# A change to a kernel

A Trainium2 kernel in raw Bass. Each change is traced through the code before it is run; then its result is given, and at the end why.

## The inputs

From the reference program:

~~~python
kernel_name = 'mk_vit_tower_cls_d1_tok_img768_r4_4e0fca'
~~~

The reference program's inputs, by name, type and shape:

~~~text
x: float32 [64, 224, 224, 3]
cls_tok: float32 [1, 1, 192]
L0_tok_W: float32 [192, 768]
L0_tok_b: float32 [192]
L0_tok_cls_token: float32 [1, 1, 192]
L0_tok_pos_embed: float32 [1, 197, 192]
L0_attn_W_attn: float32 [192, 576]
L0_attn_b_attn: float32 [576]
L0_attn_W_proj: float32 [192, 192]
L0_attn_b_proj: float32 [192]
L0_ffn_phi: float32 [64, 16, 192]
L0_ffn_ln_g: float32 [64, 192]
L0_ffn_ln_b: float32 [64, 192]
L0_ffn_w1: float32 [64, 192, 384]
L0_ffn_b1: float32 [64, 384]
L0_ffn_w2: float32 [64, 384, 192]
L0_ffn_b2: float32 [64, 192]
~~~

## The kernel

This version passes the check below. Parts that the changes do not touch are left out, as marked.

~~~python
from contextlib import ExitStack
import concourse.bass as bass
from concourse import mybir
F32 = mybir.dt.float32
F32R = mybir.dt.float32r
ALU = mybir.AluOpType
ACT = mybir.ActivationFunctionType
AX = mybir.AxisListType
def vit_tower(
    nc: bass.Bass,
    x: bass.AP,
    cls_tok: bass.AP,
    W: bass.AP,
    b: bass.AP,
    cls_token: bass.AP,
    pos_embed: bass.AP,
    W_attn: bass.AP,
    b_attn: bass.AP,
    W_proj: bass.AP,
    b_proj: bass.AP,
    phi: bass.AP,
    ln_g: bass.AP,
    ln_b: bass.AP,
    w1: bass.AP,
    b1: bass.AP,
    w2: bass.AP,
    b2: bass.AP,
    out: bass.AP,
):
    B, IMG, _, CH = x.shape
    EMB, PD = W.shape
    PATCH = 16
    SIDE = IMG // PATCH
    NPATCH = SIDE * SIDE
    TOK = NPATCH + 2
    TT = TOK // 2
    TE = TT + TT % 2
    HP = NPATCH // 2
    HI = SIDE // 2
    PX = PATCH * CH
    HEADS = 12
    WIN = 6
    HS = EMB // HEADS
    HG = 4
    GROUPS = HEADS // HG
    FC = 96
    NX, NPX, _ = phi.shape
    SLOTS = NX * NPX
    SJ = SLOTS // 128
    HID = w1.shape[2]
    HC = HID // 128
    ROWS = B * NPX
    RJ = ROWS // 128
    KC = PD // 128
    CAUS = 3 * TT
    SCALE = float(HS) ** -0.5
    NEG = -1.0e30
    EPS = 1e-5
    EPS_NORM = 1e-6
    assert TOK == 2 * TT and EMB == 2 * FC and SJ * 16 == 128 and RJ == 8 and B % 2 == 0 and NX % 2 == 0
    ctx = ExitStack()
    with ctx:
        def sb(name, shape, dtype=F32):
            return ctx.enter_context(nc.sbuf_tensor(name, shape, dtype))
        def sbp(phase, name, shape, dtype=F32):
            return phase.enter_context(nc.sbuf_tensor(name, shape, dtype))
        def sem(name):
            return ctx.enter_context(nc.semaphore(name))
        def wait_past(eng, signal, value):
            if not (isinstance(value, int) and value <= 0):
                eng.wait_ge(signal, value)
        ctx.enter_context(nc.allow_non_contiguous_dma(reason="small biases, transposed once"))
        xs_d = nc.dram_tensor("xs_scratch", (NX, B, NPX, EMB), F32, kind="Internal").ap()
        ys_d = nc.dram_tensor("ys_scratch", (NX, B, NPX, EMB), F32, kind="Internal").ap()
        ct_d = nc.dram_tensor("combine_scratch", (B, 128, SJ * TOK), F32, kind="Internal").ap()
        h2_d = nc.dram_tensor("residual_scratch", (B, TT, 2 * EMB), F32, kind="Internal").ap()
        ps = ctx.enter_context(nc.psum_tensor("ps", [128, 8, 512], F32))
# ... lines 78 to 80 left out
        WT = sb("WT", [128, KC, EMB])
# ... lines 82 to 111 left out
        S = sbp(phase_a, "S", [TT, HEADS, CAUS])
        mx = sbp(phase_a, "mx", [TT, 2, HEADS])
        PT = sbp(phase_a, "PT", [TT, 3, HEADS, TT])
# ... lines 115 to 124 left out
        LT = sbp(phase_a, "LT", [128, SJ, TOK])
# ... lines 126 to 131 left out
        CT = sbp(phase_a, "CT", [128, SJ, TOK])
        E = sbp(phase_a, "E", [TT, 2, SLOTS])
        rz = sbp(phase_a, "rz", [128, SJ])
        xs = sbp(phase_a, "xs", [128, SJ, EMB])
        DMA_LOADS = sem("setup_loaded")
# ... lines 137 to 164 left out
        N_LOADS = 0
        with nc.Block() as blk:
# ... lines 167 to 181 left out
            N_LOADS = len(loads)
            @blk.sync
            def _(sp):
                sp.wait_ge(s_memset, 1)
                for dst, src in loads:
                    sp.dma_start(dst, src).then_inc(DMA_LOADS, 16)
# ... lines 188 to 206 left out
            def _(dve):
# ... lines 208 to 210 left out
                dve.memset(vaug[:, :, HEADS:, :], 0.0)
                dve.memset(xn2[:, :, :], 1.0)
                dve.memset(xn1T[FC:FC + 1, 0, :], 1.0)
                dve.wait_ge(s_ident, 1)
                dve.tensor_reduce(parity2, ident[:, :].rearrange("p (a c) -> p c a", c=2), AX.X,
                                  ALU.add).then_inc(s_par2, 1)
                dve.tensor_reduce(row_rest, ident[:, :].rearrange("p (s u r) -> p s u r", s=4, u=2)[:, :, 1, :],
                                  AX.XY, ALU.add).then_inc(s_par2, 1)
                dve.wait_ge(s_par2, 2)
                dve.tensor_scalar(minus_rest[:, :], row_rest, -1.0, None, ALU.mult)
                dve.tensor_copy(parity.rearrange("p (a c) -> p a c", c=2),
                                parity2.unsqueeze(1).broadcast_to([128, 64, 2])).then_inc(s_par, 1)
                dve.wait_ge(DMA_LOADS, 16 * N_LOADS)
                for hh in range(2):
                    dve.tensor_copy(wre[:, hh, :].rearrange("p (a b c) -> p a b c", a=PATCH, b=PATCH),
                                    wraw[:, hh, :].rearrange("p (c a b) -> p a b c", a=PATCH, b=PATCH)
                                    ).then_inc(s_reorder, 1)
                for hh in range(2):
                    for qk in range(2):
                        for u in range(2):
                            parts = FC + 1 - hh
                            dve.tensor_scalar(wqk[0:parts, hh, qk, :, u * HS:(u + 1) * HS],
                                              watt[0:parts, hh, qk * EMB:(qk + 1) * EMB].rearrange(
                                                  "p (n r) -> p n r", r=HS),
                                              -1.0 if (qk, u) == (0, 1) else 1.0, None, ALU.mult)
                dve.tensor_tensor(posb[:, :, :], posb[:, :, :], posadd, ALU.add).then_inc(s_posb, 1)
                dve.tensor_tensor(phisq, phin, phin, ALU.mult).then_inc(s_phisq, 1)
                dve.wait_ge(s_phisum, 1)
                dve.tensor_scalar(phirs, ps[:, 0:4, 0:2 * EMB].rearrange("p k (j d) -> p k j d", j=2),
                                  EPS_NORM, None, ALU.add).then_inc(s_phieps, 1)
                dve.wait_ge(s_phipow, 1)
                dve.reciprocal(phihalf, phihalf).then_inc(s_newton, 1)
                dve.wait_ge(s_newton, 1)
                dve.tensor_tensor(phisq, phihalf, phihalf, ALU.mult).then_inc(s_newton, 1)
                dve.wait_ge(s_newton, 2)
                dve.scalar_tensor_tensor(out=phisq, in0=phisq, scalar=-0.5, in1=phirs, op0=ALU.mult,
                                         op1=ALU.mult).then_inc(s_newton, 1)
                dve.wait_ge(s_newton, 3)
                dve.scalar_tensor_tensor(out=phihalf, in0=phisq, scalar=1.5, in1=phihalf, op0=ALU.add,
                                         op1=ALU.mult).then_inc(s_newton, 1)
                dve.wait_ge(s_newton, 4)
                dve.tensor_tensor(phin, phin, phihalf, ALU.mult).then_inc(s_phin, 1)
                dve.wait_ge(s_sT, 1)
                dve.tensor_copy(WT[:, :, :], ps[:, 4:7, 0:2 * EMB].rearrange("p k (c e) -> p k c e", c=2)
                                ).then_inc(s_sE, 1)
                dve.wait_ge(s_sT, 2)
                dve.tensor_copy(gT[:, :, :], ps[0:FC, 7, 0:2 * NX].rearrange("p (c n) -> p c n", c=2))
                dve.tensor_copy(bT[:, :, :], ps[0:FC, 7, 2 * NX:4 * NX].rearrange("p (c n) -> p c n", c=2))
                dve.tensor_copy(b1T[:, :, :], ps[:, 7, 4 * NX:7 * NX].rearrange("p (c n) -> p c n", c=HC)
                                ).then_inc(s_sE, 1)
                dve.wait_ge(s_sT, 3)
                dve.tensor_copy(phiT[:, :, :, :], ps[0:FC, 0:4, :].rearrange("p k n -> p (k n)")
                                ).then_inc(s_sE, 1)
            @blk.scalar
            def _(act):
                act.wait_ge(s_phieps, 1)
                act.activation(phihalf, phirs, ACT.Sqrt).then_inc(s_phipow, 1)
            @blk.tensor
            def _(pe):
                pe.wait_ge(DMA_LOADS, 16 * N_LOADS)
                pe.wait_ge(s_ident, 1)
                pe.wait_ge(s_reorder, 2)
                for k in range(KC):
                    for hh in range(2):
                        mm = pe.transpose(ps[:, 4 + k // 2, (k % 2) * EMB + hh * FC:(k % 2) * EMB + (hh + 1) * FC],
                                          wre[:, hh, k * 128:(k + 1) * 128], ident[0:FC, 0:FC])
                mm.then_inc(s_sT, 1)
                for n, (src, parts, width) in enumerate(
                        [(graw[:, 0:FC], FC, 0), (graw[:, FC:], FC, 0), (braw[:, 0:FC], FC, 0), (braw[:, FC:], FC, 0)]
                        + [(b1raw[:, c * 128:(c + 1) * 128], 128, 0) for c in range(HC)]):
                    mm = pe.transpose(ps[0:parts, 7, n * NX:(n + 1) * NX], src, ident[0:NX, 0:NX])
                mm.then_inc(s_sT, 1)
                pe.wait_ge(s_par, 1)
                pe.wait_ge(s_phisq, 1)
                for k in range(4):
                    mm = pe.matmul(ps[:, k, 0:2 * EMB], parity, phisq[:, 2 * k:2 * k + 2, :],
                                   start=True, stop=True)
                mm.then_inc(s_phisum, 1)
                pe.wait_ge(s_phin, 1)
                pe.wait_ge(s_phieps, 1)
                for hh in range(2):
                    for j in range(SJ):
                        k = hh * SJ + j
                        mm = pe.transpose(ps[0:FC, k // 4, (k % 4) * 128:(k % 4 + 1) * 128],
                                          phin[:, j, hh * FC:(hh + 1) * FC], ident[:, :])
                mm.then_inc(s_sT, 1)
        x_loaded = sem("x_loaded")
        xT_ready = sem("xT_ready")
        xT_copied = sem("xT_copied")
        Z_ready = sem("Z_ready")
        h_ready = sem("h_ready")
        hb_ready = sem("hb_ready")
        st1_ready = sem("st1_ready")
        mv1_ready = sem("mv1_ready")
        ve1_ready = sem("ve1_ready")
        rs1_ready = sem("rs1_ready")
        xn1_ready = sem("xn1_ready")
        xn1T_ready = sem("xn1T_ready")
        xn1T_copied = sem("xn1T_copied")
        qk_ready = sem("qk_ready")
        q_high_ready = sem("q_high_ready")
        q_split = sem("q_split")
        k_high_ready = sem("k_high_ready")
        k_split = sem("k_split")
        v_ready = sem("v_ready")
        v_copied = sem("v_copied")
        S_ready = sem("S_ready")
        S_masked = sem("S_masked")
        mx_ready = sem("mx_ready")
        S_shifted = sem("S_shifted")
        P_ready = sem("P_ready")
        PT_ready = sem("PT_ready")
        PT_copied = sem("PT_copied")
        O_ready = sem("O_ready")
        rden_ready = sem("rden_ready")
        on_ready = sem("on_ready")
        onT_ready = sem("onT_ready")
        onT_copied = sem("onT_copied")
        proj_ready = sem("proj_ready")
        h2_ready = sem("h2_ready")
        h2_stored = sem("h2_stored")
        st2_ready = sem("st2_ready")
        mv2_ready = sem("mv2_ready")
        ve2_ready = sem("ve2_ready")
        rs2_ready = sem("rs2_ready")
        xn2_ready = sem("xn2_ready")
        xn2T_ready = sem("xn2T_ready")
        xn2T_copied = sem("xn2T_copied")
        LT_ready = sem("LT_ready")
        LT_copied = sem("LT_copied")
        smax_ready = sem("smax_ready")
        tpart_ready = sem("tpart_ready")
        tpartT_ready = sem("tpartT_ready")
        tmax_ready = sem("tmax_ready")
        tdiag_ready = sem("tdiag_ready")
        tbc_ready = sem("tbc_ready")
        tbc_copied = sem("tbc_copied")
        U_ready = sem("U_ready")
        CT_ready = sem("CT_ready")
        CT_stored = sem("CT_stored")
        Td_ready = sem("Td_ready")
        TdT_ready = sem("TdT_ready")
        E_ready = sem("E_ready")
        Xs_ready = sem("Xs_ready")
        rz_ready = sem("rz_ready")
        xs_ready = sem("xs_ready")
        xs_stored = sem("xs_stored")
        def seg(bank, width=TOK):
            return ps[:, bank, 0:2 * width].rearrange("p (c t) -> p c t", c=2)
        def head_keys(dst, g):
            return dst[32 * g:32 * (g + 1), :, g, :]
        class pe_att:
            @staticmethod
            def patches(pe, i):
                pe.wait_ge(x_loaded, (i + 1) * (16 * SIDE))
                wait_past(pe, E_ready, 2 * i - 3)
                for k in range(KC):
                    for t in range(2):
                        mm = pe.transpose(ps[:, 3 + k // 2, (k % 2) * NPATCH + t * HP:(k % 2) * NPATCH + (t + 1) * HP],
                                          xin[:, t, k * 128:(k + 1) * 128], ident[0:HP, 0:HP])
                mm.then_inc(xT_ready, 1)
            @staticmethod
            def embed(pe, i):
                pe.wait_ge(xT_copied, i + 1)
                wait_past(pe, S_masked, i * GROUPS * 2)
                for t in range(2):
                    for k in range(KC):
                        mm = pe.matmul(ps[0:TT, 0, t * EMB:(t + 1) * EMB], xT[:, k, t * TT:(t + 1) * TT],
                                       WT[:, k, :], start=(k == 0), stop=(k == KC - 1))
                mm.then_inc(Z_ready, 1)
            @staticmethod
            def turn(pe, i, src, bank, ready, done):
                pe.wait_ge(ready, i + 1)
                for t in range(2):
                    for c in range(2):
                        mm = pe.transpose(ps[0:FC, bank, c * TOK + t * TT:c * TOK + (t + 1) * TT],
                                          src[:, t, c * FC:(c + 1) * FC], ident[0:TT, 0:TT])
                mm.then_inc(done, 1)
            @staticmethod
            def qk(pe, i, j):
                if j == 0:
                    pe.wait_ge(xn1T_copied, i + 1)
                for qk in range(2):
                    for c in range(2):
                        n = FC + 1 - c
                        mm = pe.matmul(ps[:, j, qk * TOK:(qk + 1) * TOK], wqk[0:n, c, qk, HG * j:HG * (j + 1), :],
                                       xn1T[0:n, c, :], start=(c == 0), stop=(c == 1))
                if j == GROUPS - 1:
                    mm.then_inc(qk_ready, 1)
            @staticmethod
            def v(pe, i):
                wait_past(pe, h2_ready, i)
                for t in range(2):
                    for c in range(2):
                        n = FC + 1 - c
                        mm = pe.matmul(ps[0:TT, 4, t * EMB:(t + 1) * EMB], xn1T[0:n, c, t * TT:(t + 1) * TT],
                                       watt[0:n, c, 2 * EMB:3 * EMB], start=(c == 0), stop=(c == 1))
                mm.then_inc(v_ready, 1)
            @staticmethod
            def scores(pe, i, j):
                if j == 0:
                    pe.wait_ge(q_split, i + 1)
                    pe.wait_ge(k_split, i + 1)
                else:
                    pe.wait_ge(S_masked, (i * GROUPS + j) * 2)
                for k, keys in enumerate((k_high, k_rest)):
                    pe.matmul(ps[0:TT, 0, 0:HG * TE], qT[:, j, 0:TT], keys[:, j, :, 0:TE],
                              start=(k == 0), stop=(k == 1))
                for k, keys in enumerate((k_high, k_rest)):
                    for g in range(0, HG, 2):
                        mm = pe.matmul(ps[0:TT, 1 + g // 2, :].rearrange("p (g t) -> p g t", g=2)[:, :, 0:TOK],
                                       qT[:, j, TT:TOK], keys[:, j, g:g + 2, :], start=(k == 0), stop=(k == 1))
                mm.then_inc(S_ready, 1)
            @staticmethod
            def probs_turn(pe, i, j, embedded):
                pe.wait_ge(P_ready, i * GROUPS + j + 1)
                if j == 0:
                    pe.wait_ge(xT_copied, embedded)
                elif j == 1:
                    pe.wait_ge(PT_copied, i * GROUPS + 1)
                else:
                    pe.wait_ge(h_ready, embedded)
                    pe.wait_ge(S_masked, (i + 1) * GROUPS * 2)
                for c in range(3):
                    for g in range(HG):
                        mm = pe.transpose(ps[0:TT, (3, 3, 0)[j] + c, g * TT:(g + 1) * TT],
                                          S[:, HG * j + g, c * TT:(c + 1) * TT], ident[0:TT, 0:TT])
                mm.then_inc(PT_ready, 1)
            @staticmethod
            def weigh(pe, i, part):
                pe.wait_ge(PT_copied, i * GROUPS + 2 + part)
                pe.wait_ge(v_copied, i + 1)
                W1 = HS + 1
                for n in (range(2 * HG), range(2 * HG, HEADS))[part]:
                    for t in range(2):
                        o = ps[0:TT, 3 + t, n * W1:(n + WIN) * W1]
                        for kt in range(t + 1):
                            mm = pe.matmul(o, PT[:, t + kt, n, :], vaug[:, kt, n:n + WIN, :],
                                           start=(kt == 0), stop=(kt == t))
                if part == 1:
                    mm.then_inc(O_ready, 1)
            @staticmethod
            def proj(pe, i):
                pe.wait_ge(onT_copied, i + 1)
                for t in range(2):
                    for c in range(2):
                        mm = pe.matmul(ps[0:TT, 4, t * EMB:(t + 1) * EMB], onT[:, c, t * TT:(t + 1) * TT],
                                       wproj[:, c, :], start=(c == 0), stop=(c == 1))
                mm.then_inc(proj_ready, 1)
        class act_att:
            @staticmethod
            def patches(act, i):
                act.wait_ge(xT_ready, i + 1)
                wait_past(act, Z_ready, i)
                for k in range(3):
                    cp = act.activation(xT[:, 2 * k:2 * k + 2, 2:TOK], seg(3 + k, NPATCH), ACT.Copy)
                cp.then_inc(xT_copied, 1)
            @staticmethod
            def turn(act, i, dst, bank, ready, done, free=None):
                act.wait_ge(ready, i + 1)
                if free is not None:
                    wait_past(act, free, i)
                act.activation(dst[0:FC, :, :], ps[0:FC, bank, 0:2 * TOK].rearrange("p (c t) -> p c t", c=2),
                               ACT.Copy).then_inc(done, 1)
            @staticmethod
            def qk(act, i):
                act.wait_ge(qk_ready, i + 1)
                wait_past(act, S_ready, i * GROUPS)
                act.activation(q_high[:, :, :], ps[:, 0:GROUPS, 0:TOK], ACT.Copy).then_inc(q_high_ready, 1)
                for g in range(HG):
                    act.activation(head_keys(k_high, g), ps[32 * g:32 * (g + 1), 0:GROUPS, TOK:2 * TOK],
                                   ACT.Copy).then_inc(k_high_ready, 1)
            @staticmethod
            def v(act, i):
                act.wait_ge(v_ready, i + 1)
                wait_past(act, O_ready, i)
                act.activation(vaug[:, :, 0:HEADS, 0:HS],
                               ps[0:TT, 4, 0:2 * EMB].rearrange("p (t n r) -> p t n r", t=2, r=HS),
                               ACT.Copy).then_inc(v_copied, 1)
            @staticmethod
            def probs(act, i, j):
                act.wait_ge(S_shifted, i * GROUPS + j + 1)
                s = S[:, HG * j:HG * (j + 1), :]
                act.activation(s, s, ACT.Exp).then_inc(P_ready, 1)
            @staticmethod
            def probs_turn(act, i, j):
                act.wait_ge(PT_ready, i * GROUPS + j + 1)
                if j == 0:
                    wait_past(act, O_ready, i)
                act.activation(PT[:, :, HG * j:HG * (j + 1), :].rearrange("p c g t -> p c (g t)"),
                               ps[0:TT, (3, 3, 0)[j]:(6, 6, 3)[j], 0:HG * TT],
                               ACT.Copy).then_inc(PT_copied, 1)
        def layernorm_stats(dve, i, src, st, mv, src_ready, st_ready, mv_ready):
            dve.wait_ge(src_ready, i + 1)
            for t in range(2):
                s_ = dve.bn_stats(st[:, t, :], src[:, t, :])
            s_.then_inc(st_ready, 1)
            dve.wait_ge(st_ready, i + 1)
            dve.memset(spare[:, :], 0.0)
            for t in range(2):
                s_ = dve.bn_aggr(mv[:, t, :], st[:, t, :])
            s_.then_inc(mv_ready, 1)
        class dve_att:
            @staticmethod
            def embed(dve, i):
                dve.wait_ge(Z_ready, i + 1)
                wait_past(dve, hb_ready, i)
                dve.tensor_tensor(h[:, :, :], ps[0:TT, 0, 0:2 * EMB].rearrange("p (t e) -> p t e", t=2),
                                  posb[:, :, :], ALU.add).then_inc(h_ready, 1)
                layernorm_stats(dve, i, h, st1, mv1, h_ready, st1_ready, mv1_ready)
            @staticmethod
            def norm1(dve, i):
                dve.wait_ge(rs1_ready, i + 1)
                wait_past(dve, xn1T_ready, i)
                for t in range(2):
                    s_ = dve.tensor_scalar(xn1[:, t, :], h[:, t, :], mv1[:, t, 0:1], rs1[:, t:t + 1],
                                           ALU.subtract, ALU.mult)
                s_.then_inc(xn1_ready, 1)
            @staticmethod
            def k(dve, i):
                wait_past(dve, S_ready, i * GROUPS)
                for g in range(HG):
                    dve.wait_ge(k_high_ready, i * HG + g + 1)
                    sp_ = dve.tensor_tensor(head_keys(k_rest, g),
                                            ps[32 * g:32 * (g + 1), 0:GROUPS, TOK:2 * TOK],
                                            head_keys(k_high, g), ALU.subtract)
                sp_.then_inc(k_split, 1)
                dve.wait_ge(q_high_ready, i + 1)
                dve.scalar_tensor_tensor(out=qT[:, :, :], in0=ps[:, 0:GROUPS, 0:TOK],
                                         scalar=minus_rest[:, 0:1], in1=q_high[:, :, :],
                                         op0=ALU.mult, op1=ALU.add).then_inc(q_split, 1)
# ... lines 542 to 567 left out
            @staticmethod
            def weigh(dve, i):
                dve.wait_ge(O_ready, i + 1)
                o = ps[0:TT, 3:5, 0:HEADS * (HS + 1)].rearrange("p t (n r) -> p t n r", n=HEADS)
                dve.reciprocal(rden[:, :, :], o[:, :, :, HS]).then_inc(rden_ready, 1)
                dve.wait_ge(rden_ready, i + 1)
                wait_past(dve, onT_ready, i)
                for t in range(2):
                    m = dve.tensor_tensor(on[:, t, :].rearrange("p (n r) -> p n r", r=HS), o[:, t, :, 0:HS],
                                          rden[:, t, :].unsqueeze(2).broadcast_to([TT, HEADS, HS]), ALU.mult)
                m.then_inc(on_ready, 1)
            @staticmethod
            def resid(dve, i):
                dve.wait_ge(proj_ready, i + 1)
                dve.wait_ge(hb_ready, i + 1)
                wait_past(dve, h2_stored, i * 16)
                dve.tensor_tensor(h2[:, :, :], ps[0:TT, 4, 0:2 * EMB].rearrange("p (t e) -> p t e", t=2),
                                  hb[:, :, :], ALU.add).then_inc(h2_ready, 1)
                layernorm_stats(dve, i, h2, st2, mv2, h2_ready, st2_ready, mv2_ready)
            @staticmethod
            def norm2(dve, i):
                dve.wait_ge(rs2_ready, i + 1)
                wait_past(dve, Xs_ready, i * 4)
                for t in range(2):
                    s_ = dve.tensor_scalar(xn2[:, t, 0:EMB], h2[:, t, :], mv2[:, t, 0:1], rs2[:, t:t + 1],
                                           ALU.subtract, ALU.mult)
                s_.then_inc(xn2_ready, 1)
        def pool_rstd(pool, i, mv, ve, rs, mv_ready, ve_ready, rs_ready, reader):
            pool.wait_ge(mv_ready, i + 1)
            pool.tensor_tensor(ve[:, :], mv[:, :, 1], eps_ln[0:TT, 0:2], ALU.add).then_inc(ve_ready, 1)
            pool.wait_ge(ve_ready, i + 1)
            wait_past(pool, reader, i)
            pool.tensor_tensor(rs[:, :], ve[:, :], minus_half[0:TT, 0:2], ALU.pow).then_inc(rs_ready, 1)
        class pe_moe:
            @staticmethod
            def logits(pe, i, k, v_images):
                if k == 0:
                    pe.wait_ge(xn2T_copied, i + 1)
                    wait_past(pe, tbc_copied, i)
                if k == 1:
                    wait_past(pe, xs_ready, i * 4)
                if k == 3:
                    pe.wait_ge(v_copied, v_images)
                for j in (2 * k, 2 * k + 1):
                    for c in range(2):
                        mm = pe.matmul(ps[:, (5, 6, 7, 4)[k], (j % 2) * TOK:(j % 2 + 1) * TOK], phiT[:, c, j, :],
                                       xn2T[:, c, :], start=(c == 0), stop=(c == 1))
                mm.then_inc(LT_ready, 1)
            @staticmethod
            def tokmax_turn(pe, i):
                pe.wait_ge(tpart_ready, i + 1)
                for t in range(2):
                    mm = pe.transpose(ps[0:TT, 5, t * 128:(t + 1) * 128], tok_part[:, t * TT:(t + 1) * TT],
                                      ident[:, :])
                mm.then_inc(tpartT_ready, 1)
            @staticmethod
            def tokmax_spread(pe, i):
                pe.wait_ge(tdiag_ready, i + 1)
                for t in range(2):
                    mm = pe.matmul(ps[:, 5, 256 + t * TT:256 + (t + 1) * TT], ones[:, :], tok_diag[:, t, :],
                                   start=True, stop=True)
                mm.then_inc(tbc_ready, 1)
            @staticmethod
            def shifted_turn(pe, i):
                pe.wait_ge(Td_ready, 2 * (i + 1))
                pe.wait_ge(LT_copied, (i + 1) * 4)
                for t in range(2):
                    for j in range(SJ):
                        mm = pe.transpose(ps[0:TT, 4 + 2 * t + j // 4, (j % 4) * 128:(j % 4 + 1) * 128],
                                          Td[:, j, t * TT:(t + 1) * TT], ident[:, :])
                mm.then_inc(TdT_ready, 1)
            @staticmethod
            def dispatch(pe, i, k):
                if k == 0:
                    pe.wait_ge(E_ready, 2 * (i + 1))
                if k >= 2:
                    pe.wait_ge(xs_ready, i * 4 + k - 1)
                for j in (2 * k, 2 * k + 1):
                    for t in range(2):
                        mm = pe.matmul(ps[:, 6 + k % 2, (j % 2) * (EMB + 1):(j % 2 + 1) * (EMB + 1)],
                                       E[:, t, j * 128:(j + 1) * 128], xn2[:, t, :],
                                       start=(t == 0), stop=(t == 1))
                mm.then_inc(Xs_ready, 1)
        class act_moe:
            @staticmethod
            def logits(act, i, k):
                act.wait_ge(LT_ready, i * 4 + k + 1)
                if k == 0:
                    wait_past(act, U_ready, i)
                    wait_past(act, tpart_ready, i)
                act.activation(LT[:, 2 * k:2 * k + 2, :], seg((5, 6, 7, 4)[k]), ACT.Copy).then_inc(LT_copied, 1)
            @staticmethod
            def spread(act, i):
                act.wait_ge(tbc_ready, i + 1)
                wait_past(act, U_ready, i)
                act.activation(tok_bc[:, :], ps[:, 5, 256:256 + TOK], ACT.Copy).then_inc(tbc_copied, 1)
            @staticmethod
            def combine(act, i):
                act.wait_ge(U_ready, i + 1)
                act.activation(CT[:, :, :], CT[:, :, :], ACT.Exp).then_inc(CT_ready, 1)
            @staticmethod
            def dispatch(act, i):
                act.wait_ge(TdT_ready, i + 1)
                wait_past(act, Xs_ready, i * 4)
                for t in range(2):
                    act.activation(E[:, t, :], ps[0:TT, 4 + 2 * t:6 + 2 * t, :].rearrange("p k n -> p (k n)"),
                                   ACT.Exp).then_inc(E_ready, 1)
        class dve_moe:
            @staticmethod
            def slotmax(dve, i, half):
                js = slice(half * SJ // 2, (half + 1) * SJ // 2)
                dve.wait_ge(LT_copied, i * 4 + 2 * (half + 1))
                dve.tensor_reduce(slot_max[:, js], LT[:, js, :], AX.X, ALU.max).then_inc(smax_ready, 1)
            @staticmethod
            def shift(dve, i, half):
                js = slice(half * SJ // 2, (half + 1) * SJ // 2)
                dve.wait_ge(smax_ready, 2 * i + half + 1)
                wait_past(dve, TdT_ready, i)
                dve.tensor_tensor(Td[:, js, :], LT[:, js, :],
                                  slot_max[:, js].unsqueeze(2).broadcast_to([128, SJ // 2, TOK]),
                                  ALU.subtract).then_inc(Td_ready, 1)
            @staticmethod
            def tokpart(dve, i):
                wait_past(dve, tpartT_ready, i)
                dve.tensor_reduce(tok_part[:, :], LT[:, :, :].rearrange("p j t -> p t j"), AX.X,
                                  ALU.max).then_inc(tpart_ready, 1)
            @staticmethod
            def tokmax(dve, i):
                dve.wait_ge(tpartT_ready, i + 1)
                dve.tensor_reduce(tok_max[:, :], ps[0:TT, 5, 0:256].rearrange("p (t n) -> p t n", t=2), AX.X,
                                  ALU.max).then_inc(tmax_ready, 1)
                dve.wait_ge(tmax_ready, i + 1)
                for t in range(2):
                    d = dve.tensor_scalar(tok_diag[:, t, :], ident[0:TT, 0:TT], tok_max[:, t:t + 1], None,
                                          ALU.mult)
                d.then_inc(tdiag_ready, 1)
            @staticmethod
            def dispatch(dve, i, k):
                n = i * 4 + k + 1
                o = seg(6 + k % 2, EMB + 1)
                dve.wait_ge(Xs_ready, n)
                dve.reciprocal(rz[:, 2 * k:2 * k + 2], o[:, :, EMB]).then_inc(rz_ready, 1)
                dve.wait_ge(rz_ready, n)
                if k == 0:
                    wait_past(dve, xs_stored, i * 16)
                dve.tensor_tensor(xs[:, 2 * k:2 * k + 2, :], o[:, :, 0:EMB],
                                  rz[:, 2 * k:2 * k + 2].unsqueeze(2).broadcast_to([128, 2, EMB]),
                                  ALU.mult).then_inc(xs_ready, 1)
        def load_x(sp, i):
            for r in range(SIDE):
                src = x[i, r * PATCH:(r + 1) * PATCH, :, :].rearrange(
                    "a (j b) c -> j a (b c)", j=SIDE)
                p0 = (r % HI) * SIDE
                dst = xin[p0:p0 + SIDE, r // HI, :].rearrange("p (a f) -> p a f", a=PATCH)
                sp.dma_start(dst, src).then_inc(x_loaded, 16)
        PE_ORDER = ["a.s0", "m.dturn", "a.s1", "e.patches", "m.x0", "a.s2", "a.p0", "m.x1", "e.embed", "a.p1",
                    "a.p2", "a.w0", "e.turn1", "m.tokmax", "a.w1", "m.spread", "e.q0", "a.turno", "e.q1", "m.x2",
                    "a.proj", "m.x3", "e.q2", "a.turn2", "e.v", "l.0", "l.1", "l.2", "l.3"]
        ACT_ORDER = ["m.dturn", "e.patches", "a.s0", "a.p0", "a.s1", "a.s2", "a.p1", "a.p2", "e.turn1",
                     "m.spread", "a.turno", "m.combine", "a.turn2", "e.v", "e.qk", "l.0", "l.1", "l.2", "l.3"]
        DVE_ORDER = ["m.slot0", "m.shift0", "m.slot1", "m.shift1", "a.s0", "a.s1", "a.s2", "m.x0", "e.embed", "m.x1",
                     "e.norm1", "m.tokpart", "m.tokmax", "a.weigh", "m.x2", "a.proj", "a.turn2", "m.x3", "e.k"]
        def run_pe(pe, i, parts):
            for s in PE_ORDER:
                if s[0] not in parts:
                    continue
                if s == "e.patches":
                    pe_att.patches(pe, i + 1)
                elif s == "e.embed":
                    pe_att.embed(pe, i + 1)
                elif s == "e.turn1":
                    wait_past(pe, xs_ready, 4 * i - 2)
                    pe_att.turn(pe, i + 1, xn1, 7, xn1_ready, xn1T_ready)
                elif s in ("e.q0", "e.q1", "e.q2"):
                    pe_att.qk(pe, i + 1, int(s[3]))
                elif s == "e.v":
                    pe_att.v(pe, i + 1)
                elif s in ("a.s0", "a.s1", "a.s2"):
                    pe_att.scores(pe, i, int(s[3]))
                elif s in ("a.p0", "a.p1", "a.p2"):
                    pe_att.probs_turn(pe, i, int(s[3]), i + 2 if "e" in parts else B)
                elif s in ("a.w0", "a.w1"):
                    pe_att.weigh(pe, i, int(s[3]))
                elif s == "a.turno":
                    pe_att.turn(pe, i, on, 3, on_ready, onT_ready)
                elif s == "a.proj":
                    pe_att.proj(pe, i)
                elif s == "a.turn2":
                    pe_att.turn(pe, i, xn2, 3, xn2_ready, xn2T_ready)
                elif s[0] == "l":
                    pe_moe.logits(pe, i, int(s[2]), i + 2 if "e" in parts else B)
                elif s == "m.tokmax":
                    pe_moe.tokmax_turn(pe, i - 1)
                elif s == "m.spread":
                    pe_moe.tokmax_spread(pe, i - 1)
                elif s == "m.dturn":
                    pe_moe.shifted_turn(pe, i - 1)
                elif s[:3] == "m.x":
                    pe_moe.dispatch(pe, i - 1, int(s[3]))
        def run_act(act, i, parts):
            for s in ACT_ORDER:
                if s[0] not in parts:
                    continue
                if s == "e.patches":
                    act_att.patches(act, i + 1)
                elif s == "e.turn1":
                    wait_past(act, v_ready, i + 1)
                    act_att.turn(act, i + 1, xn1T, 7, xn1T_ready, xn1T_copied)
                elif s == "e.qk":
                    act_att.qk(act, i + 1)
                elif s == "e.v":
                    act_att.v(act, i + 1)
                elif s in ("a.s0", "a.s1", "a.s2"):
                    act_att.probs(act, i, int(s[3]))
                elif s in ("a.p0", "a.p1", "a.p2"):
                    act_att.probs_turn(act, i, int(s[3]))
                elif s == "a.turno":
                    wait_past(act, proj_ready, i)
                    act_att.turn(act, i, onT, 3, onT_ready, onT_copied)
                elif s == "a.turn2":
                    wait_past(act, LT_ready, i * 4)
                    act_att.turn(act, i, xn2T, 3, xn2T_ready, xn2T_copied)
                elif s[0] == "l":
                    act_moe.logits(act, i, int(s[2]))
                elif s == "m.spread":
                    act_moe.spread(act, i - 1)
                elif s == "m.combine":
                    act_moe.combine(act, i - 1)
                elif s == "m.dturn":
                    act_moe.dispatch(act, i - 1)
        def run_dve(dve, i, parts):
            for s in DVE_ORDER:
                if s[0] not in parts:
                    continue
                if s == "e.embed":
                    dve_att.embed(dve, i + 1)
                elif s == "e.norm1":
                    dve_att.norm1(dve, i + 1)
                elif s == "e.k":
                    dve_att.k(dve, i + 1)
                elif s in ("a.s0", "a.s1", "a.s2"):
                    dve_att.softmax(dve, i, int(s[3]))
                elif s == "a.weigh":
                    dve_att.weigh(dve, i)
                elif s == "a.proj":
                    dve_att.resid(dve, i)
                elif s == "a.turn2":
                    dve_att.norm2(dve, i)
                elif s in ("m.slot0", "m.slot1"):
                    dve_moe.slotmax(dve, i - 1, int(s[6]))
                elif s == "m.tokpart":
                    dve_moe.tokpart(dve, i - 1)
                elif s == "m.tokmax":
                    dve_moe.tokmax(dve, i - 1)
                elif s in ("m.shift0", "m.shift1"):
                    dve_moe.shift(dve, i - 1, int(s[7]))
                elif s[:3] == "m.x":
                    dve_moe.dispatch(dve, i - 1, int(s[3]))
        def pool_combine(pool, i):
            pool.wait_ge(tbc_copied, i + 1)
            pool.wait_ge(LT_copied, (i + 1) * 4)
            wait_past(pool, CT_stored, i * 16)
            pool.tensor_tensor(CT[:, :, :], LT[:, :, :],
                               tok_bc[:, :].unsqueeze(1).broadcast_to([128, SJ, TOK]),
                               ALU.subtract).then_inc(U_ready, 1)
        def run_pool(pool, i, parts):
            if "e" in parts:
                pool_rstd(pool, i + 1, mv1, ve1, rs1, mv1_ready, ve1_ready, rs1_ready, xn1_ready)
            if "m" in parts:
                pool_combine(pool, i - 1)
            if "a" in parts:
                pool_rstd(pool, i, mv2, ve2, rs2, mv2_ready, ve2_ready, rs2_ready, xn2_ready)
            if "e" in parts:
                wait_past(pool, h2_ready, i + 1)
                pool.tensor_tensor(hb[:, :, :], h[:, :, :],
                                   bproj[:, :].unsqueeze(1).broadcast_to([TT, 2, EMB]),
                                   ALU.add).then_inc(hb_ready, 1)
        def run_sp(sp, i, parts, load=True):
            if load:
                sp.wait_ge(xT_ready, i + 2)
                load_x(sp, i + 2)
            if "m" in parts:
                wait_past(sp, CT_ready, i)
                sp.dma_start(ct_d[i - 1], CT[:, :, :].rearrange("p j t -> p (j t)")).then_inc(CT_stored, 16)
                wait_past(sp, xs_ready, i * 4)
                sp.dma_start(xs_d[:, i - 1, :, :].rearrange("n (a j) d -> n a (j d)", a=2),
                             xs[:, :, :].rearrange("q j d -> q (j d)")).then_inc(xs_stored, 16)
            if "a" in parts:
                sp.wait_ge(h2_ready, i + 1)
                sp.dma_start(h2_d[i], h2[:, :, :].rearrange("p t e -> p (t e)")).then_inc(h2_stored, 16)
        def all_turns(eng, run):
            run(eng, -1, "e")
            run(eng, 0, "ael")
            run(eng, 1, "amel")
            with eng.Fori(2, B - 1) as i:
                run(eng, i, "amel")
            run(eng, B - 1, "aml")
            run(eng, B, "m")
        with nc.Block() as blk:
            @blk.sync
            def _(sp):
                load_x(sp, 0)
                run_sp(sp, -1, "e")
                run_sp(sp, 0, "ael")
                run_sp(sp, 1, "amel")
                with sp.Fori(2, B - 2) as i:
                    run_sp(sp, i, "amel")
                run_sp(sp, B - 2, "amel", load=False)
                run_sp(sp, B - 1, "aml", load=False)
                run_sp(sp, B, "m", load=False)
                sp.wait_ge(xs_stored, B * 16)
                sp.wait_ge(CT_stored, B * 16)
                sp.wait_ge(h2_stored, B * 16)
            @blk.tensor
            def _(pe):
                all_turns(pe, run_pe)
            @blk.scalar
            def _(act):
                all_turns(act, run_act)
            @blk.vector
            def _(dve):
                all_turns(dve, run_dve)
            @blk.gpsimd
            def _(pool):
                all_turns(pool, run_pool)
# ... lines 893 to 923 left out
        NH = 2 * HC
        def load_rows(sp, n, u):
            wait_past(sp, ehn_ready, n - 1)
            sp.dma_start(ein[u][:, :, :].rearrange("r j d -> r (j d)"),
                         xs_d[n].rearrange("b p d -> (b p) d").rearrange("(r j) d -> r (j d)", j=RJ)
                         ).then_inc(e_loaded[u], 16)
        def load_weights(sp, n, u):
            wait_past(sp, Y_copied, (n - 1) * 4)
            sp.dma_start(ew1[u][:, :, :], w1[n].rearrange("(c p) f -> p c f", p=FC)).then_inc(w_loaded[u], 16)
            sp.dma_start(ew2[u][:, :, :], w2[n].rearrange("(c p) f -> p c f", p=128)).then_inc(w_loaded[u], 16)
            sp.dma_start(eb2[u][:, :], b2[n].partition_broadcast(128)).then_inc(w_loaded[u], 16)
        def store_expert(sp, n):
            sp.wait_ge(Y_copied, (n + 1) * 4)
            sp.dma_start(ys_d[n].rearrange("b p d -> (b p) d").rearrange("(r j) d -> r (j d)", j=RJ),
                         ys[:, :, :].rearrange("r j d -> r (j d)")).then_inc(ys_stored, 16)
        def run_sp_experts(sp, n, u, rows=True, weights=True):
            if rows:
                load_rows(sp, n + 2, u)
            if weights:
                load_weights(sp, n + 1, 1 - u)
            store_expert(sp, n)
# ... lines 945 to 964 left out
        def expert_pre_pe(pe, n):
            pe.wait_ge(ehn_ready, n + 1)
            wait_past(pe, ehT_copied, n * 4)
            for c in range(2):
                for hh in range(2):
                    for t in range(4):
                        mm = pe.transpose(ps[0:FC, 2 * c + hh, t * 128:(t + 1) * 128],
                                          ehn[:, 4 * hh + t, c * FC:(c + 1) * FC], ident[:, :])
                    mm.then_inc(ehT_ready, 1)
        def expert_pre_act(act, n, u):
            act.wait_ge(col_ready, n + 1)
            wait_past(act, H_ready, n * NH)
            for c in range(2):
                for hh in range(2):
                    act.wait_ge(ehT_ready, n * 4 + 2 * c + hh + 1)
                    act.activation(ehT[:, c, hh * 512:(hh + 1) * 512], ps[0:FC, 2 * c + hh, :], ACT.Identity,
                                   bias=col[u][0:FC, 2 + c:3 + c], scale=col[u][0:FC, c:c + 1]
                                   ).then_inc(ehT_copied, 1)
        def expert_pe(pe, n, u, k):
            pe.wait_ge(w_loaded[u], k * 48)
            pe.wait_ge(ehT_copied, (n + 1) * 4)
            for m in range(NH):
                if m >= 2:
                    pe.wait_ge(H_copied, n * NH + m - 1)
                else:
                    wait_past(pe, H_copied, n * NH)
                for c in range(2):
                    mm = pe.matmul(ps[:, 4 + m % 2, :], ew1[u][:, c, (m // 2) * 128:(m // 2 + 1) * 128],
                                   ehT[:, c, (m % 2) * 512:(m % 2 + 1) * 512], start=(c == 0), stop=(c == 1))
                mm.then_inc(H_ready, 1)
        def expert_act(act, n, u):
            wait_past(act, Y_ready, n * 4)
            for m in range(NH):
                act.wait_ge(H_ready, n * NH + m + 1)
                act.activation(hid[:, m // 2, (m % 2) * 512:(m % 2 + 1) * 512], ps[:, 4 + m % 2, :], ACT.Gelu,
                               bias=col[u][:, 4 + m // 2:5 + m // 2]).then_inc(H_copied, 1)
# ... lines 1001 to 1013 left out
        def expert_dve(dve, n, u):
            wait_past(dve, ys_stored, n * 16)
            for m in range(4):
                dve.wait_ge(Y_ready, n * 4 + m + 1)
                dve.tensor_tensor(ys[:, 2 * m:2 * m + 2, :],
                                  ps[:, 6 + m % 2, 0:2 * EMB].rearrange("p (t e) -> p t e", t=2),
                                  eb2[u][:, :].unsqueeze(1).broadcast_to([128, 2, EMB]),
                                  ALU.add).then_inc(Y_copied, 1)
        with nc.Block() as blk:
            @blk.sync
            def _(sp):
                load_rows(sp, 0, 0)
                load_weights(sp, 0, 0)
                load_rows(sp, 1, 1)
                for u in range(2):
                    run_sp_experts(sp, u, u)
                with sp.Fori(1, NX // 2 - 1) as i:
                    for u in range(2):
                        run_sp_experts(sp, 2 * i + u, u)
                run_sp_experts(sp, NX - 2, 0, rows=False)
                run_sp_experts(sp, NX - 1, 1, rows=False, weights=False)
                sp.wait_ge(ys_stored, NX * 16)
# ... lines 1036 to 1053 left out
            def _(act):
                expert_pre_act(act, 0, 0)
                for u in range(2):
                    expert_act(act, u, u)
                    expert_pre_act(act, u + 1, 1 - u)
                with act.Fori(1, NX // 2 - 1) as i:
                    for u in range(2):
                        expert_act(act, 2 * i + u, u)
                        expert_pre_act(act, 2 * i + u + 1, 1 - u)
                expert_act(act, NX - 2, 0)
                expert_pre_act(act, NX - 1, 1)
                expert_act(act, NX - 1, 1)
# ... lines 1066 to 1081 left out
            def _(pool):
                with pool.Fori(0, NX) as n:
                    pool.wait_ge(emv_ready, n + 1)
                    pool.tensor_tensor(eve[:, :], emv[:, :, 1], eps_ln[:, :], ALU.add).then_inc(eve_ready, 1)
                    pool.wait_ge(eve_ready, n + 1)
                    pool.tensor_tensor(ers[:, :], eve[:, :], minus_half[:, :], ALU.pow).then_inc(ers_ready, 1)
        phase_b.close()
        YW = EMB + 1
        NB = 4
# ... lines 1091 to 1101 left out
        def load_comb(sp, i, u):
            sp.dma_start(cct[u].rearrange("p j t -> p (j t)"), ct_d[i]).then_inc(c_loaded[u], 16)
            sp.dma_start(cys[u][:, :, 0:EMB], ys_d[:, i, :, :].rearrange("n (a j) d -> n a (j d)", a=2)
                         ).then_inc(c_loaded[u], 16)
            sp.dma_start(ch2[u][:, :, :].rearrange("p t e -> p (t e)"), h2_d[i]).then_inc(c_loaded[u], 16)
        def store_out(act, i, u):
            act.wait_ge(cout_ready, i + 1)
            for t in range(2):
                act.dma_start(out[i, t * TT:(t + 1) * TT, :], cout[u][:, t, :]).then_inc(out_stored[u], 16)
        def comb_pe(pe, i, u, k):
            pe.wait_ge(c_loaded[u], k * 48)
            wait_past(pe, cout_ready, i - NB + 1)
            for t in range(2):
                for j in range(SJ):
                    mm = pe.matmul(ps[0:TT, u, t * YW:(t + 1) * YW], cct[u][:, j, t * TT:(t + 1) * TT],
                                   cys[u][:, j, :], start=(j == 0), stop=(j == SJ - 1))
            mm.then_inc(comb_ready, 1)
        def comb_dve(dve, i, u, k):
            dve.wait_ge(c_loaded[u], k * 48)
            dve.wait_ge(comb_ready, i + 1)
            dve.reciprocal(crd[u][:, :], ps[0:TT, u, 0:2 * YW].rearrange("p (t e) -> p t e", t=2)[:, :, EMB]
                           ).then_inc(crd_ready, 1)
            dve.wait_ge(crd_ready, i + 1)
            wait_past(dve, out_stored[u], (k - 1) * 32)
            for t in range(2):
                o = dve.scalar_tensor_tensor(out=cout[u][:, t, :], in0=ps[0:TT, u, t * YW:t * YW + EMB],
                                             scalar=crd[u][:, t:t + 1], in1=ch2[u][:, t, :],
                                             op0=ALU.mult, op1=ALU.add)
            o.then_inc(cout_ready, 1)
        with nc.Block() as blk:
            @blk.sync
            def _(sp):
                sp.wait_ge(ones_set, NB)
                for u in range(NB):
                    load_comb(sp, u, u)
                with sp.Fori(0, B // NB - 1) as i:
                    for u in range(NB):
                        sp.wait_ge(cout_ready, NB * i + u + 1)
                        load_comb(sp, NB * i + NB + u, u)
            @blk.scalar
            def _(act):
                with act.Fori(0, B // NB) as i:
                    for u in range(NB):
                        store_out(act, NB * i + u, u)
                for u in range(NB):
                    act.wait_ge(out_stored[u], B // NB * 32)
            @blk.tensor
            def _(pe):
                pe.wait_ge(ones_set, NB)
                for u in range(NB):
                    comb_pe(pe, u, u, 1)
                with pe.Fori(1, B // NB) as i:
                    for u in range(NB):
                        comb_pe(pe, NB * i + u, u, i + 1)
            @blk.vector
            def _(dve):
                for u in range(NB):
                    dve.memset(cys[u][:, :, :], 1.0).then_inc(ones_set, 1)
                for u in range(NB):
                    comb_dve(dve, u, u, 1)
                with dve.Fori(1, B // NB) as i:
                    for u in range(NB):
                        comb_dve(dve, NB * i + u, u, i + 1)
_INS = ['x', 'cls_tok', 'L0_tok_W', 'L0_tok_b', 'L0_tok_cls_token', 'L0_tok_pos_embed', 'L0_attn_W_attn',
        'L0_attn_b_attn', 'L0_attn_W_proj', 'L0_attn_b_proj', 'L0_ffn_phi', 'L0_ffn_ln_g', 'L0_ffn_ln_b',
        'L0_ffn_w1', 'L0_ffn_b1', 'L0_ffn_w2', 'L0_ffn_b2']
_OUTS = [((64, 198, 192), 'float32')]
def kernel(**inputs):
# ... lines 1170 to 1175 left out
    for name in _INS:
        a = _np.ascontiguousarray(inputs[name])
        arrays[f"in_{name}_dram"] = a
        args.append(nc.dram_tensor(f"in_{name}_dram", a.shape, _mybir.dt.from_np(a.dtype), kind="ExternalInput").ap())
    for i, (shape, dtype) in enumerate(_OUTS):
        dt = _mybir.dt.from_np(_np.dtype(dtype))
        args.append(nc.dram_tensor(f"out_{i}_dram", shape, dt, kind="ExternalOutput").ap())
# ... lines 1183 to 1187 left out
~~~

## The check

Each version is built for the chip and then run in the instruction-level simulator with its race detector on. The run must end, and the outputs must be finite and agree with the reference within bounds. A version can fail by a data race, a semaphore race, a deadlock, NaN or inf, wrong values, a read of memory that it has not written, or a refusal by the build. The simulator fills memory that was never written with NaN and refuses most reads of bytes that still belong to an earlier tile. The race detector takes semaphore waits and drains, with what follows from them, as order. Queue order serves between TensorE's matmuls and transposes, except in the row-tile case below; on another engine it does not order a compute instruction's write after an earlier compute instruction's read, whatever the distance. It also counts as data races, when nothing orders them, two engines on one PSUM bank and 32-partition quadrant, reads included; two matmuls from different row tiles of one tiling mode into one bank and quadrant; and two Pool instructions in which different Q7 cores both read or both write the same 16 partitions, the cores being counted from each operand's start partition. A wait on an engine's compute instruction covers its earlier compute instructions. Most reads of SBUF or PSUM bytes last written under another tensor's name are refused, padding included.

## Change 1, to the kernel above

~~~diff
--- before.py
+++ after.py
@@ -720,13 +720,13 @@
                 p0 = (r % HI) * SIDE
                 dst = xin[p0:p0 + SIDE, r // HI, :].rearrange("p (a f) -> p a f", a=PATCH)
                 sp.dma_start(dst, src).then_inc(x_loaded, 16)
-        PE_ORDER = ["a.s0", "m.dturn", "a.s1", "e.patches", "m.x0", "a.s2", "a.p0", "m.x1", "e.embed", "a.p1",
-                    "a.p2", "a.w0", "e.turn1", "m.tokmax", "a.w1", "m.spread", "e.q0", "a.turno", "e.q1", "m.x2",
-                    "a.proj", "m.x3", "e.q2", "a.turn2", "e.v", "l.0", "l.1", "l.2", "l.3"]
-        ACT_ORDER = ["m.dturn", "e.patches", "a.s0", "a.p0", "a.s1", "a.s2", "a.p1", "a.p2", "e.turn1",
-                     "m.spread", "a.turno", "m.combine", "a.turn2", "e.v", "e.qk", "l.0", "l.1", "l.2", "l.3"]
+        PE_ORDER = ["a.s0", "m.dturn", "a.s1", "e.patches", "m.x0", "a.s2", "a.p0", "m.x1", "e.embed", "a.p1", "a.p2",
+                    "a.w0", "e.turn1", "m.tokmax", "a.w1", "m.spread", "e.q0", "a.turno", "e.q1", "e.q2", "a.proj",
+                    "m.x2", "m.x3", "a.turn2", "e.v", "l.0", "l.1", "l.2", "l.3"]
+        ACT_ORDER = ["m.dturn", "e.patches", "a.s0", "a.p0", "a.s1", "a.s2", "a.p1", "a.p2", "e.turn1", "m.spread",
+                     "a.turno", "e.qk", "m.combine", "a.turn2", "e.v", "l.0", "l.1", "l.2", "l.3"]
         DVE_ORDER = ["m.slot0", "m.shift0", "m.slot1", "m.shift1", "a.s0", "a.s1", "a.s2", "m.x0", "e.embed", "m.x1",
-                     "e.norm1", "m.tokpart", "m.tokmax", "a.weigh", "m.x2", "a.proj", "a.turn2", "m.x3", "e.k"]
+                     "e.norm1", "m.tokpart", "m.tokmax", "a.weigh", "a.proj", "m.x2", "a.turn2", "e.k", "m.x3"]
         def run_pe(pe, i, parts):
             for s in PE_ORDER:
                 if s[0] not in parts:
~~~

### Trace

1. The hunks.
   - PE_ORDER: "e.q2" moves up to follow "e.q1" (bank 2, qk_ready). "m.x2" moves behind "a.proj", next to "m.x3" (banks 6 and 7, Xs_ready; proj uses bank 4).
   - ACT_ORDER: "e.qk" moves from behind "e.v" to behind "a.turno" (reads banks 0 to 2; writes q_high and k_high).
   - DVE_ORDER: "m.x2" moves behind "a.proj" (bank 6, rz, xs). "e.k" moves ahead of "m.x3" (banks 0 to 2, k_rest, qT; then bank 7).

2. Is bank 2 free when e.q2 writes it earlier? Its last user is a.p2 (banks 0 to 2), read by ACT's probs_turn. "pe.wait_ge(PT_copied, i * GROUPS + 2 + part)" in a.w1 demands 3i+3, and a.w1 still stands before e.q0. In turn 5 that is 18, the third copy of image 5. Operand xn1T is gated at j == 0 by xn1T_copied. Free.

3. Can anything write banks 0 to 2 while ACT and DVE read the new q and k? After q2 PE runs proj (4), x2 (6), x3 (7), turn2 (3), v (4) and logits (5, 6, 7, 4). The next writer is a.s0 of the following turn, behind q_split and k_split, which DVE posts after its reads; those reads follow ACT's through q_high_ready and k_high_ready.

4. Do ACT and DVE meet on one bank and quadrant? DVE waits "k_high_ready, i * HG + g + 1" before quadrant g; ACT is then at quadrant g+1 or beyond. The full-height qT read comes after all four groups and q_high_ready. The Trainium skill states that different quadrants of a bank may be accessed together. DVE's other reads of bank 0, embed and softmax, lie before q0: h_ready and S_masked are waited for in a.p2. Softmax is partly unseen, but its S_masked count is what PE waits on.

5. Are q_high and k_high overwritten too soon? In turn i, act qk runs for image i+1 and waits S_ready 3(i+1), all scores of image i. Those scores waited q_split and k_split of image i, so DVE's earlier reads are covered too. The same count guards k_rest and qT in dve k. In turn -1 the count is 0, with no earlier image.

6. m.x2 and proj. proj writes bank 4 after onT_copied, which follows on_ready and DVE's reads of banks 3 and 4. x2 waits xs_ready 4(i-1)+1, freeing bank 6 from x0; x3 waits +2, freeing bank 7 from x1. Bank 7 also carries e.turn1: its ACT read is closed by xn1T_copied at q0, earlier on PE.

7. Does the late DVE m.x3 expose banks 6 or 7 to the logits? l.1 waits "xs_ready, i * 4", all four pieces of image i-1; l.2 (bank 7) follows it on PE. Turn B has no logits. Closed.

8. xn2: norm2 waits Xs_ready 4i, so PE's x3 must run first. PE issues x3 before a.turn2, and x3 needs only m.x1's xs_ready. DVE m.x2 or m.x3 is not in that chain, so no cycle arises.

9. Full walk of turn 2 for a cycle. ACT after a.turno waits qk_ready 4; PE posts it after a.turno and q1, with no later ACT work needed. PE proj takes onT_copied 3 from ACT. DVE resid takes proj_ready 3, then m.x2 takes Xs_ready 7, norm2 takes rs2_ready 3 from Pool, and e.k takes ACT's k_high. Pool reaches rstd2 after combine, which needs tbc_copied 2 from m.spread, ahead of e.qk on ACT. m.combine merely runs later; CT_ready 2 reaches SP afterwards. PE e.v waits h2_ready 3, already posted. All can advance.

10. Edge turns. Turn -1: ACT does patches, turn1, qk, v; PE posts qk_ready before v_ready, matching. Turn 0: DVE's weigh, proj, turn2, k have producers as above. Turn B-1 ("aml"): proj, x2, x3, turn2 on PE match DVE's proj, x2, turn2, x3.

11. Same-engine reuse on DVE: rz and xs slices of pieces 2 and 3 were read one image before; PE's l.1 waited xs_ready 4(i-1) before the Xs_ready that DVE now waits for, and xs_stored at k == 0 covers the stores. h2 and mv2: the next resid waits proj_ready, which follows xn2_ready through PE. spare is touched in the same sequence. xn1T's rewrite waits v_ready, and v still follows q2.

12. Every moved stage keeps its own wait and no count changes. The riskiest new access is DVE's later read of bank 7 in m.x3, closed by l.1's xs_ready wait. The forecast is a pass.

Verdict before the run: it passes the check (chance of passing: 95 in 100).

### Result

The version failed with a data race.

~~~text
PsumBankConflict: PSUM bank conflict (core 0): PE WRITE(ps) and the earlier Activation READ(ps) both use PSUM bank 4, partitions 0-31, and nothing orders them: the earlier instruction is Activation instruction #11 and engine PE is only synchronized with Activation instructions through #10.
Prior Instruction I-1397 : ACT Activation wait:S[v_ready]>=1 out=[dt.float32@vaug_set:[[578, 99], [289, 2], [17, 12], [1, 16]]] in=[dt.float32@ps_set+2048:[[4096, 99], [1, 384]], 0, 1, 0] func=ActivationFunctionType.Copy  update:S[v_copied]++1
Current Instruction I-471 :  PE Matmult out=[dt.float32@ps_set+2048:[[4096, 128], [1, 98]]] in=[dt.float32@ident_set:[[128, 98], [1, 98]], dt.float32@xin_set+256:[[1536, 98], [1, 128]]] start_tensor_calc=True stop_tensor_calc=True is_transpose=True tile_size=(128, 128) tile_position=(0, 0) 
~~~

## Trying a fix

PE instruction I-471, a transpose of xin into bank 4, belongs to pe_att.patches for image 1 in turn 0. Activation instruction #11, I-1397, is act_att.v for image 0, reading that bank in turn -1; PE is synchronized only through #10. Turn -1 has no logits, so no v_copied wait separates the two. Before, ACT ran "e.v" ahead of "e.qk", and scores' q_split and k_split waits covered the bank 4 read. The ACT_ORDER line placing "e.qk" ahead of "e.v" removes that cover. A repair must order the image i-1 value copy before patches i: v_copied at least i. Waiting in patches keeps the early "e.qk". Later turns already have it through l.3; other bank 4 writers follow patches or wait there.

~~~diff
--- before.py
+++ after.py
@@ -364,4 +364,5 @@
             def patches(pe, i):
                 pe.wait_ge(x_loaded, (i + 1) * (16 * SIDE))
+                wait_past(pe, v_copied, i)
                 wait_past(pe, E_ready, 2 * i - 3)
                 for k in range(KC):
~~~

For image 1 the wait is v_copied 1, exactly the increment of I-1397, so bank 4 is free before I-471. Image 0 skips it. The count cannot block: the value copy of image i-1 belongs to the preceding turn and needs only PE work issued before patches. In later turns l.3 has already demanded the same count. The remaining risk is a second fault hidden by the early stop, such as one in left-out softmax lines; the printed waits of the moved stages appear complete. Chance of passing: 93 in 100.

The patched version passed the check.

The run confirms the wait: the race is gone and the check passes; the version was not run on a chip. It cures the fault. In turn 0 the transposes into bank 3 now wait as well, an overlap given up; a wait at `k == 2` would spare them. "other bank 4 writers follow patches or wait there" is false: `m.dturn` precedes patches and waits `LT_copied`. "needs only PE work" omits DVE and Pool work.

## Why change 1 failed

Deciding rule, from the check and the Trainium skill's PSUM page: two engines on one bank and quadrant must be ordered. Before the change the v copy preceded the q_high and k_high copies on ACT, so the waits in `a.s0` covered it.

On a chip the unordered access is a real hazard, a collision or v overwritten early. Whether timing would make the two meet was not run and is not settled.

The trace in hindsight. Step 10 left the deciding question out. It wrote "Turn -1: ACT does patches, turn1, qk, v" and only matched producers to consumers; it never asked what PE's later waits had inherited from v preceding qk. Step 3 followed banks 0 to 2, step 6 took bank 4 only for proj, and no step visited bank 4 in the next `e.patches`. Step 12's "Every moved stage keeps its own wait" assumed that a stage's own waits are all its protection. Its choice of the DVE read of bank 7 as the riskiest new access was wrong, and so was its forecast.

Listing bank 4's users would have shown it: the ACT read in `act_att.v`, then `pe.transpose(ps[:, 3 + k // 2, ...` at k = 2, 3. Searching PE in the failing version for `v_copied` finds only `weigh` and `logits`. `weigh` comes after patches, and turn -1 has no "l".

Step 4 closed bank 0 by `a.p2`, which turn -1 lacks; there `xn1T_copied` closes it.

To carry over. When a stage moves ahead of another on one engine's queue, list which other-engine accesses were ordered only because the passed-over stage came before the moved stage's semaphore, and test this in every turn, the prologue turns included, where other stages' waits may be absent.
